# A change to a kernel

A Trainium2 kernel in raw Bass. Each change is traced through the code before it is run; then its result is given, and at the end why.

## The inputs

From the reference program:

~~~python
kernel_name = 'mk_prb_d1_jaxref_r8_0222c1'
~~~

The reference program's inputs, by name, type and shape:

~~~text
L0_attn_q_input: float32 [4, 512, 256]
L0_attn_Wq: float32 [256, 256]
L0_attn_bq: float32 [256]
L0_attn_Wk: float32 [16, 256]
L0_attn_bk: float32 [16]
L0_attn_Wv: float32 [16, 256]
L0_attn_bv: float32 [16]
L0_attn_Wo: float32 [256, 256]
L0_attn_bo: float32 [256]
L0_ffn_w_router: float32 [256, 32]
L0_ffn_corr_bias: float32 [32]
L0_ffn_gate_w: float32 [32, 256, 176]
L0_ffn_up_w: float32 [32, 256, 176]
L0_ffn_down_w: float32 [32, 176, 256]
L0_ffn_sh_gate_w: float32 [256, 352]
L0_ffn_sh_up_w: float32 [256, 352]
L0_ffn_sh_down_w: float32 [352, 256]
~~~

## The kernel

This version passes the check below. Parts that the changes do not touch are left out, as marked.

~~~python
from contextlib import ExitStack
import numpy as np
import concourse.bass as bass
from concourse import mybir
F32 = mybir.dt.float32
BF16 = mybir.dt.bfloat16
F16 = mybir.dt.float16
U32 = mybir.dt.uint32
I32 = mybir.dt.int32
ALU = mybir.AluOpType
ACT = mybir.ActivationFunctionType
AX = mybir.AxisListType.X
P = 128
B, T, D = 4, 512, 256
NTOK = B * T
NT = NTOK // P
IT = T // P
KC = D // P
NH, HD = 16, 16
E, M = 32, 176
MC = M // 2
G, GE = 8, 4
TOPK = 6
K0 = 64
VRK = K0 + HD
LAST = 2
NPB = 3
NOB = 5
WCOL = KC * 2 * M + 2 * D
GU = KC * 2 * M
SUB = 2
SR = P // SUB
NSLOT = ((NTOK * TOPK) // SR + E - 1 + SUB - 1) // SUB
FULL = NTOK + P
ROUNDS = NSLOT // 2
assert NSLOT % 2 == 0
TOKEN = D + E
ROW = TOKEN + 4
HUGE = 3e38
BIG = 1e30
EPS = 1e-5
SCALE = 0.25
ST_GROUP = 4
NG = NH // ST_GROUP
NPX = 4
NXN = 8
NXG = 8
NY = 6
AHEAD = 4
NST = 4
S_BANKS, O_BANK, X_BANK = (4, 5), 6, 7
HEADS_SUM = 8
QP, KP = (0, 0, 1, 1, 0, 2), (0, 1, 0, 1, 2, 0)
X_CUTS = ((0, 2), (2, 4), (4, 8), (8, 12), (12, 16))
SH = ((0, P), (P, P), (2 * P, 2 * M - 2 * P))
DIES = ((18, 21), (21, 25), (25, 27), (27, 30), (30, 31), (31, 32))
NPAD = 4
EARLY_ROUTING, EARLY_CLEARS = 10, 18
CLEARED = (NSLOT + NPAD - 1) // NPAD
COPIED = 4
ZEROED = NTOK // (NPAD * P)
INITS = COPIED + SUB * 2 + 2 * (SUB - 1) * ZEROED + IT
NIX = 8
NCP = 2
PIECES = 8
TAIL_ORDER = (0, 1, 3, 2)
ROUND = float(1 << 23)
class Once:
    def __init__(self, eng):
        self.eng, self.top = eng, {}
    def wait_ge(self, sem, value):
        if value > self.top.get(id(sem), 0):
            self.top[id(sem)] = value
            self.eng.wait_ge(sem, value)
class Chain:
    def __init__(self, sem):
        self.sem, self.n = sem, 0
    def mark(self, ins):
        ins.then_inc(self.sem, 1)
        self.n += 1
        return self.n
class Plan:
    def __init__(self):
        self.steps, self.nth, self.kinds = [], {}, {}
        self.used, self.last_of = {}, [None] * 8
        self.count = [0] * 9
        self.before = {}
    def add(self, kind, *args):
        self.kinds[kind] = self.kinds.get(kind, 0) + 1
        self.nth[(kind, *args)] = self.kinds[kind]
        self.steps.append((kind, *args))
    def bank(self, key, *banks, speaker=None):
        self.before[key] = [u for u in dict.fromkeys(self.last_of[k] for k in banks) if u]
        speaker = banks[0] if speaker is None else speaker
        self.count[speaker] += 1
        self.used[key] = (speaker, self.count[speaker])
        for k in banks:
            self.last_of[k] = self.used[key]
def merged(a, b):
    out, j = [], 0
    for i, f in enumerate(a):
        out.append(f)
        upto = len(b) * (i + 1) // len(a)
        out += b[j:upto]
        j = upto
    return out
def proj_steps(*units):
    out = []
    for i in range(len(units) + 2):
        out += [(f"proj{n + 1}", *units[i - n]) for n in range(3) if 0 <= i - n < len(units)]
    return out
def max_steps(b):
    if b == 0:
        return [("maxu", b, i, h0, nh, 2) for i, nh in enumerate((4, 2, 1, 1)) for h0 in range(0, NH, nh * 2)]
    return [("maxu", b, i, h0, nh, 1) for g in range(NG) for i, nh in enumerate((4, 2, 1, 1))
            for h0 in range(g * ST_GROUP, (g + 1) * ST_GROUP, nh)]
def gate_steps(b):
    out = []
    for c in range(len(SH)):
        out += [("gate", b, c), *([("gated", b, c - 1)] if c else []), ("up", b, c)]
    return out + [("gated", b, len(SH) - 1)]
def send_steps(t0, t1):
    out = []
    for t in range(t0, t1):
        out += [("fetch", u) for u in (range(4) if t == 0 else [t + 3]) if u < NT]
        out += [("send", t, k) for k in range(TOPK)]
    return out
def load_steps(e0, e1):
    return [("load", e) for e in range(e0, e1)]
def attend_steps(streams):
    out, late, due = [], None, []
    for b in range(B):
        place, done = 0, [0] * len(streams[b])
        def filler():
            nonlocal place
            place += 1
            for n, (p0, p1, steps) in enumerate(streams[b]):
                upto = max(0, min(len(steps), -(-len(steps) * (place - p0) // (p1 - p0))))
                out.extend(steps[done[n]:upto])
                done[n] = max(done[n], upto)
        for g in range(NG):
            for j in range(IT):
                for half in range(2 if T - j * P > 256 else 1):
                    out.append(("S", b, g, j, half))
                    if half == 0:
                        filler()
                filler()
                out.extend(due[0] if due else [])
                due = due[1:]
                if late is not None:
                    out.append(("PV", *late))
                    if late[2] == IT - 1:
                        due = [[("heads", *late[:2])], []]
                        if late[1] == NG - 1:
                            due += [[("attT", late[0], 0)], [("attT", late[0], 1)]]
                filler()
                late = (b, g, j)
            if b + 2 < B:
                out.append(("stack", b + 2, g))
        assert done == [len(s) for _, _, s in streams[b]], (b, done)
    return out + [("PV", *late)]
def slots_of(j):
    return range(2 * j, 2 * j + 2) if 0 <= j < ROUNDS else ()
def make_plan():
    steps = [("stats", 0), ("stats", 1), ("norm", 0), ("rows_act", 0), ("stats", 2), ("norm", 1), ("rows_act", 1),
             ("stats", 3)]
    first = [(0, KC), (0, 0), (0, 1)]
    steps += [("proj1", *u) for u in first] + [("norm", 2), ("norm", 3), ("rows", 2), ("rows", 3), ("stats", 4), ("stats", 5)]
    steps += [("proj2", *u) for u in first] + [("gate", 0, 0), ("up", 0, 0), ("norm", 4), ("rows", 4), ("stats", 6)]
    steps += [("proj3", *u) for u in first] + [("stack", 0, 0), ("gate", 0, 1), ("up", 0, 1), ("norm", 5), ("rows", 5)]
    steps += [("stats", 7), ("norm", 6), ("rows", 6), ("norm", 7), ("rows", 7), ("gated", 0, 0), ("gated", 0, 1), ("masks",)]
    steps += [("gate", 0, 2), ("up", 0, 2), ("values", 0), ("gated", 0, 2)]
    steps += proj_steps((1, KC), (1, 0), (1, 1)) + [("values", 1), ("stack", 1, 0)]
    clears = [("clear", n) for n in range(CLEARED)]
    routing = [*[("groups", n) for n in range(3)], ("group_max",), *[("gtop", n) for n in range(4)], ("rmask",),
               *[("mtop", n) for n in range(4)], ("combine",), ("totals",), ("ranks",), ("offsets",), ("slot_experts",),
               *[("places", n) for n in range(6)]]
    steps += gate_steps(1)[:7]
    early = proj_steps((2, KC), (3, KC)) + [("values", 2), ("values", 3), ("sigmoid",)]
    later = gate_steps(1)[7:] + proj_steps((2, 0), (2, 1)) + gate_steps(2) + proj_steps((3, 0), (3, 1))
    others = early + merged(later, routing[:EARLY_ROUTING])
    steps += merged(merged(max_steps(0), others), clears[:EARLY_CLEARS])
    last = gate_steps(3)
    steps += [("clamp", 0)] + last[:4] + [("mrows", 0)] + last[4:6] + [("max_out", 0)] + last[6:] + [("warm",)]
    sends = send_steps(0, NT)
    third = len(sends) * 2 // 5
    streams = [
        [(0, 36, max_steps(1) + [("clamp", 1), ("mrows", 1)]), (38, 39, [("max_out", 1)]), (1, 42, routing[EARLY_ROUTING:]),
         (2, 36, merged(merged(clears[EARLY_CLEARS:], [("copy", n) for n in range(COPIED)]),
                        [("zero", n) for n in range(2 * ZEROED)]))],
        [(0, 36, max_steps(2) + [("clamp", 2), ("mrows", 2)]), (38, 39, [("max_out", 2)]), (14, 46, [("down", 0, i) for i in range(IT)]),
         (3, 48, sends[:third]), (8, 48, load_steps(0, DIES[0][0]))],
        [(0, 36, max_steps(3) + [("clamp", 3), ("mrows", 3)]), (38, 39, [("max_out", 3)]), (14, 40, [("down", 1, i) for i in range(IT)]),
         (0, 48, sends[third:2 * third]), (43, 44, load_steps(*DIES[0]))],
        [(14, 26, [("down", 2, i) for i in range(IT)]), (0, 28, sends[2 * third:]), (1, 2, load_steps(*DIES[1])),
         (14, 15, load_steps(*DIES[2])), (27, 28, load_steps(*DIES[3])), (35, 36, load_steps(*DIES[4])),
         (16, 17, [("spread",)]), (20, 21, [("experts",)]), (38, 39, [("first_rows",)]), (46, 47, load_steps(*DIES[5]))],
    ]
    steps += attend_steps(streams)
    steps += [("sa", 0), ("sa", 1), ("heads", B - 1, NG - 1), ("sa", 2), ("sa", 3), ("sb", 0), ("sb", 1),
              ("attT", B - 1, 0), ("attT", B - 1, 1)]
    plan = Plan()
    scores = maxes = singles = firsts = 0
    for kind, *a in steps:
        plan.add(kind, *a)
        if kind == "norm":
            for t in (2 * a[0], 2 * a[0] + 1):
                plan.bank(("norm", t), t % (4 if t < 8 else 2))
        elif kind in ("proj1", "values", "gate", "up"):
            plan.bank(("proj" if kind == "proj1" else kind, *a), 4 + firsts % 4)
            firsts += 1
        elif kind == "maxu" and a[0] == 0:
            plan.bank(("maxu", *a), 2 * (maxes % 2), 2 * (maxes % 2) + 1)
            maxes += 1
        elif kind in ("sa", "sb"):
            plan.bank((kind, *a), 2 * (kind == "sb") + a[0] % 2)
        elif kind in ("maxu", "down", "attT", "totals", "ranks", "experts"):
            plan.bank((kind, *a), S_BANKS[singles % 2])
            singles += 1
        elif kind in ("mrows", "heads"):
            plan.bank((kind, *a), X_BANK)
        elif kind == "S":
            plan.bank(("S", *a), 2 * (scores % 2), 2 * (scores % 2) + 1)
            scores += 1
        elif kind == "PV" and a[2] == 0:
            plan.bank(("O", a[0], a[1]), O_BANK, speaker=HEADS_SUM)
    for j in range(1, ROUNDS + 1):
        for i in slots_of(j + 1):
            plan.bank(("sa", i), i % 2)
        for i in slots_of(j - 1):
            plan.bank(("sc", i), 4 + i % 2)
        for i in slots_of(j):
            plan.bank(("sb", i), 2 + i % 2)
        for i in slots_of(j - 1):
            plan.bank(("sd", i), 6 + i % 2)
    for n in range(IT // 2):
        plan.bank(("tail", n), n)
    return plan
def build(nc, x, first, proj, tables, shared, sdn, wts, out):
    plan = make_plan()
    nth, used, before = plan.nth, plan.used, plan.before
    with ExitStack() as ctx:
        def sb(name, shape, dt=F32):
            return ctx.enter_context(nc.sbuf_tensor(name, shape, dt))
        def sbv(name, shape, dt=F32):
            return sb(name, shape, dt)[tuple(slice(None) for _ in shape)]
        def sem(name):
            return ctx.enter_context(nc.semaphore(name))
        def sems(name, n):
            return [sem(f"{name}{i}") for i in range(n)]
        weights = sb("weights", [P, E * WCOL])
        top = [E * WCOL - 37288]
        def carve(shape, dt=F32, parts=P):
            n = int(np.prod(shape))
            words = (n * mybir.dt.size(dt) + 31) // 32 * 8
            v = weights[0:parts, top[0]:top[0] + words]
            top[0] += words
            if dt != F32:
                v = v.bitcast(dt)
            v = v[:, 0:n]
            names = "abcd"[:len(shape)]
            if len(shape) > 1:
                v = v.rearrange(f"p ({' '.join(names)}) -> p {' '.join(names)}", **dict(zip(names, shape)))
            return v
        def parted(whole, shapes):
            at, views = 0, []
            for shape in shapes:
                n = int(np.prod(shape))
                v = whole[:, at:at + n]
                views.append(v.rearrange("p (a b) -> p a b", b=shape[-1]) if len(shape) > 1 else v)
                at += n
            assert at == whole.shape[1]
            return views
        xnT = sb("xnT", [P, KC, NTOK])
        attT = sb("attT", [P, KC, NTOK])
        first_sb = sb("first_sb", [P, P + 8 + SUB + 1 + E])
        id_sb, col_sb, sub_sb, part_sb, iota_sb = parted(first_sb, ((P,), (8,), (SUB,), (1,), (E,)))
        ecol = sbv("ecol", [P, SUB])
        shared_sb = sb("shared_sb", [P, D + KC * D + KC * 4 * M])
        bo_sb, wo_sb, sgu_sb = parted(shared_sb, ((D,), (KC, D), (KC, 4 * M)))
        last_hidden = sbv("last_hidden", [P, len(SH), T])
        first_k = sbv("first_k", [P, T], BF16)
        mask_sb = sbv("mask_sb", [P, 5, P], BF16)
        sdn_sb = sb("sdn_sb", [P, len(SH), D])
        posu = sbv("posu", [P, NT, 8], U32)
        stage = sbv("stage", [P, NST, ROW])
        v_sb = sbv("v_sb", [P, NT, 2 * HD])
        mx = sbv("mx", [P, 2, NH, IT])
        mrow = sbv("mrow", [P, 3, P])
        slot_rows = mrow.rearrange("p a b -> p (a b)")
        spread = slot_rows[:, 0:P]
        erow = slot_rows[0:1, 0:SUB * P].bitcast(I32).rearrange("p (q s) -> p q s", q=SUB)
        eid = slot_rows[:, SUB * P:SUB * P + NSLOT]
        mpart = sbv("mpart", [P, 2, 3, P], BF16)
        lrec = sbv("lrec", [P, 2, IT, ST_GROUP])
        q32 = carve([NPB, T])
        parts_sb = carve([NPB, 3, T], BF16)
        vr_sb = carve([2, T])
        stats = carve([NT, 6])
        mv = carve([NT, 2])
        rstd = carve([NT])
        half_neg = carve([NT])
        sh_act = carve([2, T])
        pexp_first = [carve([2, T]) for _ in range(NPX)]
        proj_sb = carve([KC * D + KC * VRK + KC + 1 + HD + E])
        wq_sb, wvrk_sb, bq_sb, bk_sb, bv_sb, cb_sb = parted(
            proj_sb, ((KC, D), (KC, VRK), (KC,), (1,), (HD,), (E,)))
        tables_sb = carve([E * NT + E * E + 5 * P])
        jc_sb, ltri_sb, masks32 = parted(tables_sb, ((E, NT), (E, E), (5, P)))
        pad_flat = carve([NPAD * ROW])
        pad_sb = pad_flat.rearrange("p (i c) -> p i c", i=NPAD)
        pad_token = pad_flat.bitcast(U32).rearrange("p (i c) -> p i c", i=NPAD)[:, :, TOKEN]
        scores = carve([NT, E])
        sfc = carve([NT, E + 2])
        pairs = carve([6, NT, G])
        gsum = carve([NT, G + 4])
        top8 = carve([NT, 8])
        gsel = carve([NT, G + 4])
        masked = carve([NT, E + 2])
        picked = carve([NT, E + 2])
        sel = carve([NT, E])
        selb = carve([NT, E], BF16)
        comb_flat = carve([NT * (ROW - D)])
        comb = comb_flat.rearrange("p (t e) -> p t e", t=NT)
        comb_token = comb_flat.bitcast(U32).rearrange("p (t e) -> p t e", t=NT)[:, :, E]
        cnt = carve([E])
        cmp_a = carve([E, E])
        ntile = carve([E])
        ends = carve([E])
        offs = carve([E])
        pos = carve([NT, E])
        pos8 = carve([NT, 8])
        ecmp = carve([SUB, E])
        ntile_raw = carve([2, E])
        assert top[0] >= DIES[0][0] * WCOL
        dies = []
        def until(start, *key):
            dies.append((start, top[0], key))
        start = top[0]
        xin = carve([NT, D])
        xin_flat = xin.rearrange("p t d -> p (t d)")
        hidden = [xin_flat[:, n:n + len(SH) * T].rearrange("p (c t) -> p c t", t=T) for n in (0, NT * D // 2)]
        until(start, "down", 1, IT - 1)
        start = top[0]
        qs = [carve([NH, T], BF16)]
        until(start, "S", 2, NG - 1, IT - 1, 0)
        start = top[0]
        ks = [first_k, carve([T], BF16), carve([T], BF16)]
        xn = carve([NXN, D])
        until(start, "attT", 2, 1)
        start = top[0]
        hidden += [carve([len(SH), T]), last_hidden]
        until(start, "down", 2, IT - 1)
        start = top[0]
        qs.append(carve([NH, T], BF16))
        for g in range(NG):
            dies.append((start + g * ST_GROUP * T // 2, start + (g + 1) * ST_GROUP * T // 2, ("S", 3, g, IT - 1, 0)))
        assert top[0] == E * WCOL
        early_rows = attT[:, 0, 0:2 * T].rearrange("p (a b) -> p a b", a=2)
        o_sb = [xn[:, 0:4, :].rearrange("p (a b) d -> p a (b d)", a=2)] * (B - 1) + [early_rows]
        att = [xn[:, 4:8, :]] * (B - 1) + [attT[:, 1, 0:2 * T].rearrange("p (a b) -> p a b", a=IT)]
        sgu_flat = sgu_sb.rearrange("p a b -> p (a b)")
        ores = [sgu_flat[:, i * D:(i + 1) * D] for i in range(NOB)]
        pexp_later = [xnT[:, :, i * T:(i + 1) * T] for i in range(NPX)]
        slot_at = [0]
        xflat = xnT[:, :, :].rearrange("p a b -> p (a b)")
        def slot_view(n):
            v = xflat[:, slot_at[0]:slot_at[0] + n]
            slot_at[0] += n
            return v
        xg = [stage[:, i, :] for i in range(NST)] + [slot_view(ROW) for _ in range(NXG - NST)]
        xgT = [slot_view(D).rearrange("p (a b) -> p a b", a=KC) for _ in range(4)]
        sg = [slot_view(M) for _ in range(2)]
        hh = [slot_view(M) for _ in range(2)]
        hT = [slot_view(2 * P).rearrange("p (a b) -> p a b", a=2) for _ in range(2)]
        index = slot_view(NIX).bitcast(U32)
        weight = slot_view(NIX * (E + 1)).rearrange("p (a b) -> p a b", a=NIX)
        assert slot_at[0] <= KC * NTOK
        rows_of_two = [(c, D * i) for c in range(KC) for i in range(IT)]
        ys = [attT[:, c, at:at + D] for c, at in rows_of_two[:NY]]
        second_gu = [attT[:, :, 2 * T:2 * T + 2 * M], sgu_flat[:, 0:GU].rearrange("p (a b) -> p a b", a=KC)]
        second_dn = [sgu_flat[0:MC, GU:GU + 2 * D], attT[0:MC, 1, 2 * D:4 * D]]
        bank = ctx.enter_context(nc.psum_tensor("bank", [P, 8, 512], F32))
        rows_d = nc.dram_tensor("rows_d", [NTOK, ROW], F32).ap()
        q_d = nc.dram_tensor("q_d", [B, 3, D, T], BF16).ap()
        k_d = nc.dram_tensor("k_d", [B, 3, HD, T], BF16).ap()
        xg_d = nc.dram_tensor("xg_d", [CLEARED * NPAD * P, ROW], F32).ap()
        acc_d = [nc.dram_tensor(f"acc_d{i}", [SUB * FULL, D], F32).ap() for i in range(2)]
        x_v = x.rearrange("(t p) d -> p t d", p=P)
        filled, emptied = sems("filled", 8), sems("emptied", 9)
        x_in = sems("x_in", len(X_CUTS))
        first_in, proj_in, tables_in, shared_in, sdn_in = [
            sem(n) for n in ("first_in", "proj_in", "tables_in", "shared_in", "sdn_in")]
# ... lines 394 to 414 left out
        pad_ready, sigmoid_done, silu_done = [sem(n) for n in ("pad_ready", "sigmoid_done", "silu_done")]
        proj_units = [s[1:] for s in plan.steps if s[0] == "proj1"]
        score_units = [s[1:] for s in plan.steps if s[0] == "S"]
        sub_by = {u: "dve" if u[0] == 0 or u[1] == KC else "pool" for u in proj_units}
        sub_nth = {u: sum(sub_by[v] == sub_by[u] for v in proj_units[:i + 1]) for i, u in enumerate(proj_units)}
# ... lines 420 to 423 left out
        def heads_of(j, half):
            if T - j * P > 256:
                return (2 * half, 2 * half + 1), 1
            return (0, 1, 2, 3), 2
        def pexp_of(b, u):
            return (pexp_first if b == 0 else pexp_later)[u % NPX]
        def acc_of(i):
            return i % 2 if i < NSLOT - LAST else 0
        def slot_before(i):
            return next((j for j in range(i - 1, -1, -1) if acc_of(j) == acc_of(i)), None)
        def piece(h):
            return slice(h * NT * D // PIECES, (h + 1) * NT * D // PIECES)
        def part_of(a, q):
            n = SUB * a + q
            return weights[:, n * NT * D:(n + 1) * NT * D]
        def tokens_of(rows, h, n=1):
            b, t = TAIL_ORDER[h // 2], h % 2 * IT // 2
            return rows[b * T:(b + 1) * T, :].rearrange("(p t) d -> p (t d)", t=IT)[:, t * D:(t + n * IT // 2) * D]
        def load_parts(eng, w, q):
            for a in (1, 0):
                last = max(i for i in range(NSLOT) if acc_of(i) == a)
                w.wait_ge(added[last % NY], 16 * (last // NY + 1))
                k, n = used["sd", NSLOT - 1]
                w.wait_ge(filled[k], n)
                for h in range(0, PIECES, a + 1):
                    eng.dma_start(part_of(a, q)[:, h * D * 2:(h + a + 1) * D * 2],
                                  tokens_of(acc_d[a][q * FULL:(q + 1) * FULL], h, a + 1)).then_inc(part_in[a * PIECES + h], 16)
        def sync_program(eng):
# ... lines 452 to 454 left out
            def rows(g):
                w.wait_ge(norm_done, 2 * g + 2)
                s = 2 * g % NXN
                eng.dma_start(rows_d[2 * g * P:(2 * g + 2) * P, 0:D].rearrange("(t p) d -> p t d", p=P),
                              xn[:, s:s + 2, :]).then_inc(row_out[g % 4], 16)
            def split_out(b, c):
                u = (b, c)
                i = qk_nth[u] % NPB
                r, n = (0, P) if c < KC else (K0, HD)
                w.wait_ge(low_done[sub_by[u]], sub_nth[u])
                dst = q_d[b, :, c * P:(c + 1) * P, :] if c < KC else k_d[b]
                eng.dma_start(dst.rearrange("a p t -> p a t"), parts_sb[r:r + n, i]).then_inc(qk_out[i], 16)
# ... lines 467 to 481 left out
            def clear(n):
                w.wait_ge(pad_ready, 1)
                eng.dma_start(xg_d[n * NPAD * P:(n + 1) * NPAD * P, :].rearrange("(p i) c -> p i c", i=NPAD),
                              pad_sb).then_inc(cleared, 16)
            def fetch(t):
                if t == 0:
                    w.wait_ge(comb_out, 16)
                    for i in range(4):
                        w.wait_ge(row_out[i], 32)
                w.wait_ge(sent[t % NST], 16 * TOPK * (t // NST))
                eng.dma_start(stage[:, t % NST, :], rows_d[t * P:(t + 1) * P, :]).then_inc(fetched[t % NST], 16)
# ... lines 493 to 510 left out
            def store(b, i):
                k, n = used["down", b, i]
                t = b * IT + i
                w.wait_ge(emptied[k], n)
                eng.dma_start(acc_d[0][t * P:(t + 1) * P, :], ores[t % NOB]).then_inc(stored[t % NOB], 16)
            def load_rows(i):
                if i < NST:
                    for n in range(NST):
                        w.wait_ge(sent[n], 16 * TOPK * NT // NST)
                elif i < NXG:
                    w.wait_ge(pv_done, B * NG * IT)
                if i >= NXG:
                    k, n = used["sa", i - NXG]
                    w.wait_ge(filled[k], n)
                    w.wait_ge(weight_done, i - NXG + 1)
                eng.dma_start(xg[i % NXG], xg_d[i * P:(i + 1) * P, :]).then_inc(gathered[i % NXG], 16)
            for kind, *a in plan.steps:
                if kind == "rows":
                    rows(*a)
# ... lines 530 to 555 left out
                elif kind == "load":
                    load(*a)
                elif kind == "down":
                    store(*a)
                elif kind == "first_rows":
# ... lines 561 to 569 left out
        def scalar_program(eng):
            w, own = Once(eng), Chain(act_step)
            def load_const(dst, src, done):
                eng.dma_start(dst, src).then_inc(done, 16)
            load_const(first_sb[:, :], first, first_in)
            load_const(proj_sb, proj, proj_in)
            def turned_tokens(g):
                for t in (2 * g, 2 * g + 1):
                    k, n = used["norm", t]
                    w.wait_ge(filled[k], n)
                    eng.copy(xnT[:, :, t * P:(t + 1) * P],
                             bank[:, k, 0:D].rearrange("p (a b) -> p a b", a=KC)).then_inc(emptied[k], 1)
            def rows(g):
                w.wait_ge(norm_done, 2 * g + 2)
                s = 2 * g % NXN
                eng.dma_start(rows_d[2 * g * P:(2 * g + 2) * P, 0:D].rearrange("(t p) d -> p t d", p=P),
                              xn[:, s:s + 2, :]).then_inc(row_out[g % 4], 16)
# ... lines 587 to 609 left out
            def split_mid(b, c):
                i = qk_nth[b, c] % NPB
                r, m = (0, P) if c < KC else (K0, HD)
                w.wait_ge(rest_done[sub_by[b, c]], sub_nth[b, c])
                eng.copy(parts_sb[r:r + m, i, 1, :], q32[r:r + m, i, :]).then_inc(mid_done, 1)
            def logits(b):
                k, n = used["values", b]
                vr = bank[:, k, 0:IT * (HD + E)].rearrange("p (t c) -> p t c", t=IT)
                w.wait_ge(filled[k], n)
                w.wait_ge(values_done, b + 1)
                eng.copy(scores[:, b * IT:(b + 1) * IT, :], vr[:, :, HD:HD + E]).then_inc(emptied[k], 1)
            def sigmoids():
                k, n = used["values", B - 1]
                w.wait_ge(emptied[k], n)
                flat = scores.rearrange("p t e -> p (t e)")
                eng.activation(flat, flat, ACT.Sigmoid).then_inc(sigmoid_done, 1)
            def exps(b, g, j, half):
                k, n = used["S", b, g, j, half]
                u = px_of[b, g, j, half]
                wide = (T - j * P) * heads_of(j, half)[1]
                if b == 0:
                    for i in range(4):
                        w.wait_ge(row_out[i], 32)
                if u >= NPX:
                    w.wait_ge(pv_done, nth[("PV", *score_units[u - NPX][:3])])
                w.wait_ge(filled[k], n)
                eng.activation(pexp_of(b, u)[:, :, 0:wide], bank[:, k:k + 2, 0:wide], ACT.Exp).then_inc(emptied[k], 1)
            def head_rows(b, g):
                at = b * NG + g
                if at >= 2:
                    k2, n2 = used["heads", (at - 2) // NG, (at - 2) % NG]
                    w.wait_ge(filled[k2], n2)
                w.wait_ge(pv_done, nth["PV", b, g, IT - 1])
                eng.copy(o_sb[b][:, g % 2, :], bank[:, O_BANK, :]).then_inc(emptied[HEADS_SUM], 1)
            def turned_heads(b, half):
                k, n = used["attT", b, half]
                w.wait_ge(filled[k], n)
                eng.copy(attT[:, :, b * T + half * 2 * P:b * T + (half + 1) * 2 * P].rearrange("p c (i t) -> p i c t", t=P),
                         bank[:, k, :].rearrange("p (i c t) -> p i c t", i=2, c=KC)).then_inc(emptied[k], 1)
            def max_rows(b):
                w.wait_ge(mpart_done, b + 1)
                for j in range(3):
                    eng.dma_start(qs[b % 2][96 + j:97 + j, :, :].rearrange("p h (i t) -> p (h i) t", t=P),
                                  mpart[0:NH * IT, b % 2, j, :]).then_inc(max_in[b % 2], 16)
            def gate(b, c):
                k, n = used["gate", b, c]
                u = len(SH) * b + c
                m = SH[c][1]
                if u >= 2:
                    k3, n3 = used["up", (u - 2) // len(SH), (u - 2) % len(SH)]
                    w.wait_ge(emptied[k3], n3)
                w.wait_ge(filled[k], n)
                eng.activation(sh_act[0:m, u % 2, :], bank[0:m, k, :], ACT.Silu).then_inc(emptied[k], 1)
            def slot_turned(i):
                k, n = used["sa", i]
                if i >= 4:
                    k2, n2 = used["sb", i - 4]
                    w.wait_ge(filled[k2], n2)
                w.wait_ge(filled[k], n)
                eng.copy(xgT[i % 4], bank[:, k, 0:D].rearrange("p (a b) -> p a b", a=KC)).then_inc(emptied[k], 1)
            def slot_silu(i):
                k, n = used["sb", i]
                if i >= 2:
                    k2, n2 = used["sb", i - 2]
                    w.wait_ge(emptied[k2], n2)
                w.wait_ge(filled[k], n)
                eng.activation(sg[i % 2], bank[:, k, 0:M], ACT.Silu).then_inc(silu_done, 1)
            def slot_turned_hidden(i):
                k, n = used["sc", i]
                if i >= 2:
                    k2, n2 = used["sd", i - 2]
                    w.wait_ge(filled[k2], n2)
                w.wait_ge(filled[k], n)
                eng.copy(hT[i % 2][0:MC], bank[0:MC, k, 0:2 * P].rearrange("p (a b) -> p a b", a=2)).then_inc(emptied[k], 1)
            def slot_scaled(i):
                k, n = used["sd", i]
                w.wait_ge(added[i % NY], 16 * (i // NY))
                w.wait_ge(weight_done, i + 1)
                w.wait_ge(filled[k], n)
                eng.activation(ys[i % NY], bank[:, k, 0:D], ACT.Copy, scale=weight[:, i % NIX, E:]).then_inc(emptied[k], 1)
            for kind, *a in plan.steps:
                if kind == "norm":
                    turned_tokens(*a)
# ... lines 693 to 708 left out
                elif kind == "sigmoid":
                    sigmoids()
                elif kind == "warm":
                    eng.activation(lrec[:, 0, 0, 0:1], col_sb[:, 0:1], ACT.Exp, scale=-1.0)
                elif kind == "S":
# ... lines 714 to 718 left out
                elif kind == "gate":
                    gate(*a)
                elif kind == "max_out":
                    max_rows(*a)
                elif kind == "sa":
# ... lines 724 to 736 left out
        def vector_program(eng):
# ... lines 738 to 741 left out
            def constants_ready():
                w.wait_ge(first_in, 16)
                w.wait_ge(dve_step, 1)
                eng.tensor_copy(pad_token, col_sb[:, 4:8]).then_inc(pad_ready, 1)
            def token_numbers():
                w.wait_ge(tables_in, 16)
                w.wait_ge(pool_ready, 6)
                eng.tensor_scalar(comb_token, jc_sb[:, 0, :], col_sb[:, 0:1], None, ALU.add).then_inc(tokens_ready, 1)
            def statistics(g):
                piece = next(n for n, (t0, t1) in enumerate(X_CUTS) if t0 <= 2 * g < t1)
                w.wait_ge(x_in[piece], 16)
                for t in (2 * g, 2 * g + 1):
                    own.mark(eng.bn_stats(stats[:, t, :], xin[:, t, :]))
                for t in (2 * g, 2 * g + 1):
                    w.wait_ge(dve_step, own.n - 1 + t % 2)
                    ins = eng.bn_aggr(mv[:, t, :], stats[:, t, :])
                ins.then_inc(stats_done, 1)
            def normalize(g):
                for t in (2 * g, 2 * g + 1):
                    if t >= NXN:
                        k, n = used["norm", t - NXN]
                        w.wait_ge(filled[k], n)
                        w.wait_ge(row_out[g % 4], 16)
                    w.wait_ge(stats_done, g + 1)
                    w.wait_ge(rstd_done, g + 1)
                    eng.tensor_scalar(xn[:, t % NXN, :], xin[:, t, :], mv[:, t, 0:1], rstd[:, t:t + 1],
                                      ALU.subtract, ALU.mult).then_inc(norm_done, 1)
            def split_rest(b, c):
                i, u = qk_nth[b, c] % NPB, qk_nth[b, c]
                r, m = (0, P) if c < KC else (K0, HD)
                q3 = q32[r:r + m, i, :]
                w.wait_ge(high_done, u + 1)
                eng.tensor_tensor(q3, q3, parts_sb[r:r + m, i, 0, :], ALU.subtract).then_inc(rest_done["dve"], 1)
            def split_low(b, c):
                i, u = qk_nth[b, c] % NPB, qk_nth[b, c]
                r, m = (0, P) if c < KC else (K0, HD)
                w.wait_ge(mid_done, u + 1)
                eng.tensor_tensor(parts_sb[r:r + m, i, 2, :], q32[r:r + m, i, :], parts_sb[r:r + m, i, 1, :],
                                  ALU.subtract).then_inc(low_done["dve"], 1)
            def values(b):
                k, n = used["values", b]
                vr = bank[:, k, 0:IT * (HD + E)].rearrange("p (t c) -> p t c", t=IT)
                w.wait_ge(pool_ready, 2)
                w.wait_ge(filled[k], n)
                eng.tensor_tensor(v_sb[:, b * IT:(b + 1) * IT, 0:HD], vr[:, :, 0:HD],
                                  bv_sb.unsqueeze(1).to_broadcast([P, IT, HD]), ALU.add).then_inc(values_done, 1)
            def maximum(b, i, h0, nh, pair):
                k, n = used["maxu", b, i, h0, nh, pair]
                if b >= 2:
                    k2, n2 = used["mrows", b - 2]
                    w.wait_ge(filled[k2], n2)
                w.wait_ge(filled[k], n)
                wide = nh * (i + 1) * P
                eng.tensor_reduce(
                    mx[:, b % 2, h0:h0 + nh * pair, i].rearrange("p (k h) -> p k h", k=pair),
                    bank[:, k:k + pair, 0:wide].rearrange("p k (h s) -> p k h s", h=nh), AX, ALU.max).then_inc(emptied[k], 1)
            def clamp(b):
                k, n = used[max_steps(b)[-1]]
                w.wait_ge(emptied[k], n)
                eng.tensor_scalar(mx[:, b % 2], mx[:, b % 2], -BIG / 10, -1.0, ALU.max, ALU.mult).then_inc(clamp_done, 1)
            def max_parts(b):
                k, n = used["mrows", b]
                i, rows = b % 2, NH * IT
                w.wait_ge(filled[k], n)
# ... lines 806 to 832 left out
            def top(src, dst, done, quarter):
                ts = range(IT * quarter, IT * quarter + IT)
                for t in ts:
                    own.mark(eng.max(top8[:, t, :], src[:, t, :]))
                w.wait_ge(dve_step, own.n)
                for t in ts:
                    ins = eng.match_replace(dst[:, t, :], top8[:, t, :], src[:, t, :], HUGE)
                ins.then_inc(done, 1)
            def counts():
                k, n = used["totals",]
                w.wait_ge(filled[k], n)
                eng.tensor_reduce(cnt, bank[:, k, :].rearrange("p (t e) -> p e t", e=E), AX, ALU.add).then_inc(emptied[k], 1)
            def ranks():
                k, n = used["ranks",]
                w.wait_ge(filled[k], n)
                eng.tensor_copy(pos, bank[:, k, :].rearrange("p (t e) -> p t e", e=E)).then_inc(emptied[k], 1)
                k, n = used["totals",]
                w.wait_ge(emptied[k], n)
                own.mark(eng.tensor_scalar(ntile_raw[:, 0], cnt, (SR - 1) / 2, 1.0 / SR, ALU.add, ALU.mult))
                w.wait_ge(dve_step, own.n)
                own.mark(eng.tensor_scalar(ntile_raw[:, 1], ntile_raw[:, 0], ROUND, None, ALU.add))
                w.wait_ge(dve_step, own.n)
                eng.tensor_scalar(ntile, ntile_raw[:, 1], -ROUND, None, ALU.add).then_inc(ntile_done, 1)
            def slot_experts():
                w.wait_ge(ends_ready, 1)
                w.wait_ge(first_in, 16)
                for q in range(SUB):
                    ins = eng.tensor_scalar(ecmp[:, q], ends, sub_sb[:, q:q + 1], None, ALU.is_le)
                own.mark(ins)
                w.wait_ge(dve_step, own.n)
                own.mark(eng.tensor_reduce(ecol[:, 0:SUB], ecmp, AX, ALU.add))
                w.wait_ge(dve_step, own.n)
                eng.tensor_scalar(ecol[:, 0:SUB], ecol[:, 0:SUB], float(E - 1), None, ALU.min).then_inc(slot_experts_done, 1)
            def spread_experts():
                w.wait_ge(slot_experts_done, 1)
                eng.tensor_copy(spread.rearrange("p (q r) -> p q r", q=SUB),
                                ecol[:, 0:SUB].unsqueeze(2).to_broadcast([P, SUB, SR])).then_inc(spread_ready, 1)
            def expert_numbers():
                k, n = used["experts",]
                w.wait_ge(filled[k], n)
                eng.tensor_copy(erow, bank[0:1, k, 0:SUB * P].rearrange("p (q s) -> p q s", q=SUB))
                eng.tensor_copy(eid, bank[:, k, SUB * P:SUB * P + NSLOT]).then_inc(emptied[k], 1)
            def places(n):
                k6 = slice(0, TOPK)
                if 1 <= n < 5:
                    w.wait_ge(places_ready, 1)
                    for t in range(IT * (n - 1), IT * n):
                        ins = eng.max(pos8[:, t, :], pos[:, t, :])
                    own.mark(ins)
                elif n == 5:
                    w.wait_ge(dve_step, own.n)
                    eng.tensor_scalar(posu[:, :, k6], pos8[:, :, k6], -1.0, None, ALU.add).then_inc(places_done, 1)
            def gated(b, c):
                (k, n), (k2, n2) = used["gate", b, c], used["up", b, c]
                m, u = SH[c][1], len(SH) * b + c
                w.wait_ge(emptied[k], n)
                w.wait_ge(filled[k2], n2)
                eng.tensor_tensor(hidden[b][0:m, c, :], sh_act[0:m, u % 2, :], bank[0:m, k2, :],
                                  ALU.mult).then_inc(emptied[k2], 1)
            def with_bias(b, i):
                k, n = used["down", b, i]
                t = b * IT + i
                w.wait_ge(stored[t % NOB], 16 * (t // NOB))
                w.wait_ge(shared_in, 16)
                w.wait_ge(filled[k], n)
                eng.tensor_tensor(ores[t % NOB], bank[:, k, 0:D], bo_sb, ALU.add).then_inc(emptied[k], 1)
            def slot_gated(i):
                k, n = used["sb", i]
                if i >= 2:
                    k2, n2 = used["sc", i - 2]
                    w.wait_ge(filled[k2], n2)
                w.wait_ge(silu_done, i + 1)
                eng.tensor_tensor(hh[i % 2], sg[i % 2], bank[:, k, M:2 * M], ALU.mult).then_inc(emptied[k], 1)
            def slot_weight(i):
                w.wait_ge(gathered[i % NXG], 16 * (i // NXG + 1))
                if i >= NIX:
                    w.wait_ge(added[(i - NIX) % NY], 16 * ((i - NIX) // NY + 1))
                eng.tensor_scalar(index[:, i % NIX:i % NIX + 1], xg[i % NXG][:, TOKEN:TOKEN + 1].bitcast(U32),
                                  part_sb, None, ALU.add)
                own.mark(eng.scalar_tensor_tensor(weight[:, i % NIX, 0:E], iota_sb, eid[:, i:i + 1],
                                                  xg[i % NXG][:, D:TOKEN], ALU.is_equal, ALU.mult))
                w.wait_ge(dve_step, own.n)
                eng.tensor_reduce(weight[:, i % NIX, E:], weight[:, i % NIX, 0:E], AX, ALU.add).then_inc(weight_done, 1)
            second = {}
            def second_gate_up(i):
                if i == 0:
                    k2, n2 = used["experts",]
                    w.wait_ge(emptied[k2], n2)
                    k2, n2 = used["down", B - 2, IT - 1]
                    w.wait_ge(filled[k2], n2)
                    for t in range((B - 1) * IT):
# ... lines 924 to 931 left out
            def second_down(i):
                if i == 1:
                    k, n = used["attT", B - 1, 1]
                    w.wait_ge(filled[k], n)
                if i >= NCP:
                    k, n = used["sd", i - NCP]
                    w.wait_ge(filled[k], n)
                eng.tensor_copy(second_dn[i % NCP], weights[0:MC, bass.ds(second[i] * WCOL + GU, 2 * D)]
                                ).then_inc(second_dn_done, 1)
            for kind, *a in plan.steps:
                if kind == "stats":
                    statistics(*a)
# ... lines 944 to 951 left out
                elif kind == "maxu":
                    maximum(*a)
                elif kind == "clamp":
                    clamp(*a)
                elif kind == "mrows":
                    max_parts(*a)
                elif kind == "heads":
# ... lines 959 to 986 left out
                elif kind == "gated":
                    gated(*a)
                elif kind == "down":
                    with_bias(*a)
                elif kind == "sa" and a[0] < 2:
# ... lines 992 to 1006 left out
            def add_parts(a, h):
                w.wait_ge(part_in[a * PIECES + h // (a + 1) * (a + 1)], 16 * SUB)
                return eng.tensor_tensor(part_of(a, 0)[:, piece(h)], part_of(a, 0)[:, piece(h)], part_of(a, 1)[:, piece(h)], ALU.add)
# ... lines 1010 to 1021 left out
        def gpsimd_program(eng):
# ... lines 1023 to 1026 left out
            def deviations(g):
                ts = slice(2 * g, 2 * g + 2)
                w.wait_ge(stats_done, g + 1)
                own.mark(eng.tensor_scalar(rstd[:, ts], mv[:, ts, 1], EPS, None, ALU.add))
                w.wait_ge(pool_ready, 1)
                w.wait_ge(pool_step, own.n)
                eng.tensor_tensor(rstd[:, ts], rstd[:, ts], half_neg[:, ts], ALU.pow).then_inc(rstd_done, 1)
            def split_rest(b, c):
                i, u = qk_nth[b, c] % NPB, qk_nth[b, c]
                w.wait_ge(high_done, u + 1)
                eng.tensor_tensor(q32[:, i, :], q32[:, i, :], parts_sb[:, i, 0, :],
                                  ALU.subtract).then_inc(rest_done["pool"], 1)
            def split_low(b, c):
                i, u = qk_nth[b, c] % NPB, qk_nth[b, c]
                w.wait_ge(mid_done, u + 1)
                eng.tensor_tensor(parts_sb[:, i, 2, :], q32[:, i, :], parts_sb[:, i, 1, :],
                                  ALU.subtract).then_inc(low_done["pool"], 1)
            def group_pairs(n):
                if n == 0:
                    w.wait_ge(sigmoid_done, 1)
                    w.wait_ge(proj_in, 16)
                    w.wait_ge(pool_ready, 6)
                    own.mark(eng.tensor_tensor(sfc[:, :, 0:E], scores, cb_sb.unsqueeze(1).to_broadcast([P, NT, E]), ALU.add))
                    w.wait_ge(pool_step, own.n)
                for i, (a, c) in enumerate((((0, 1), (0, 2)), ((0, 3), (1, 2)), ((1, 3), (2, 3)))[n]):
                    eng.tensor_tensor(pairs[:, 2 * n + i], grp[:, :, :, a], grp[:, :, :, c], ALU.add).then_inc(pairs_ready, 1)
            def group_mask():
                w.wait_ge(gtop_done, 4)
                own.mark(eng.tensor_scalar(gsel[:, :, 0:G], gsel[:, :, 0:G], HUGE, None, ALU.is_ge))
                w.wait_ge(pool_step, own.n)
                own.mark(eng.tensor_scalar(gsel[:, :, 0:G], gsel[:, :, 0:G], -1.0, BIG, ALU.add, ALU.mult))
                w.wait_ge(pool_step, own.n)
                eng.tensor_tensor(masked[:, :, 0:E].rearrange("p t (g k) -> p t g k", k=GE), grp,
                                  gsel[:, :, 0:G].unsqueeze(3).to_broadcast([P, NT, G, GE]), ALU.add).then_inc(masked_ready, 1)
            def combine():
                w.wait_ge(mtop_done, 4)
                own.mark(eng.tensor_scalar(sel, picked[:, :, 0:E], HUGE, None, ALU.is_ge))
                w.wait_ge(pool_step, own.n)
                eng.tensor_copy(selb, sel).then_inc(selb_ready, 1)
                eng.tensor_tensor(comb[:, :, 0:E], sel, scores, ALU.mult).then_inc(comb_ready, 1)
            def offsets():
                w.wait_ge(ntile_done, 1)
                eng.tensor_tensor(cmp_a, ltri_sb, ntile.unsqueeze(1).to_broadcast([P, E, E]), ALU.mult).then_inc(below_ready, 1)
                w.wait_ge(below_done, 1)
                eng.tensor_tensor(ends, offs, ntile, ALU.add).then_inc(ends_ready, 1)
                eng.tensor_scalar(offs, offs, float(SR), 1.0, ALU.mult, ALU.add).then_inc(offs_ready, 1)
            def places():
                k, n = used["ranks",]
                w.wait_ge(emptied[k], n)
                w.wait_ge(offs_ready, 1)
                own.mark(eng.tensor_tensor(pos, pos, offs.unsqueeze(1).to_broadcast([P, NT, E]), ALU.add))
                w.wait_ge(pool_step, own.n)
                eng.tensor_tensor(pos, pos, sel, ALU.mult).then_inc(places_ready, 1)
            pace = 0
            def send(t, k):
                if t == 0 and k == 0:
                    w.wait_ge(cleared, 16 * CLEARED)
                    w.wait_ge(places_done, 1)
                w.wait_ge(fetched[t % NST], 16 * (t // NST + 1))
                w.wait_ge(pv_done, pace)
                eng.indirect_dma_start(
                    out=xg_d[:, :], out_offset=bass.IndirectOffsetOnAxis(ap=posu[:, t, k:k + 1], axis=0),
                    in_=stage[:, t % NST, :], in_offset=None).then_inc(sent[t % NST], 16)
            for kind, *a in plan.steps:
                if kind == "stats":
                    if a[0] == 1:
# ... lines 1093 to 1132 left out
        def tensor_program(eng):
            w = Once(eng)
            def turn_tokens(g):
                w.wait_ge(first_in, 16)
                for t in (2 * g, 2 * g + 1):
                    k, n = used["norm", t]
                    for k2, n2 in before["norm", t]:
                        w.wait_ge(emptied[k2], n2)
                    w.wait_ge(norm_done, t + 1)
                    for c in range(KC):
                        ins = eng.transpose(bank[:, k, c * P:(c + 1) * P], xn[:, t % NXN, c * P:(c + 1) * P], id_sb)
                    ins.then_inc(filled[k], 1)
# ... lines 1145 to 1158 left out
            def turn_values(b):
                k, n = used["values", b]
                for k2, n2 in before["values", b]:
                    w.wait_ge(emptied[k2], n2)
                k2, n2 = used["proj", b, KC]
                w.wait_ge(emptied[k2], n2)
                for i in range(IT):
                    ins = eng.transpose(bank[:, k, i * (HD + E):(i + 1) * (HD + E)],
                                        vr_sb[0:HD + E, b % 2, i * P:(i + 1) * P], id_sb[0:HD + E, 0:HD + E])
                ins.then_inc(filled[k], 1)
# ... lines 1169 to 1186 left out
            def turn_max(b):
                k, n = used["mrows", b]
                for k2, n2 in before["mrows", b]:
                    w.wait_ge(emptied[k2], n2)
                w.wait_ge(clamp_done, b + 1)
                eng.transpose(bank[0:NH * IT, k, 0:P], mx[:, b % 2].rearrange("p h i -> p (h i)"),
                              id_sb).then_inc(filled[k], 1)
# ... lines 1194 to 1225 left out
            def turn_heads(b, g):
                k, n = used["heads", b, g]
                k2, n2 = used["O", b, g]
                for k3, n3 in before["heads", b, g]:
                    w.wait_ge(emptied[k3], n3)
                w.wait_ge(emptied[k2], n2)
                for i in range(IT):
                    ins = eng.transpose(bank[:, k, i * P:(i + 1) * P], o_sb[b][:, g % 2, i * P:(i + 1) * P], id_sb)
                ins.then_inc(filled[k], 1)
            def turn_attention(b, half):
                k, n = used["attT", b, half]
                for k2, n2 in before["attT", b, half]:
                    w.wait_ge(emptied[k2], n2)
                k2, n2 = used["heads", b, NG - 1]
                w.wait_ge(emptied[k2], n2)
                for i in range(2 * half, 2 * half + 2):
                    for c in range(KC):
                        ins = eng.transpose(bank[:, k, ((i % 2) * KC + c) * P:((i % 2) * KC + c + 1) * P],
                                            att[b][:, i, c * P:(c + 1) * P], id_sb)
                ins.then_inc(filled[k], 1)
            def totals():
                k, n = used["totals",]
                for k2, n2 in before["totals",]:
                    w.wait_ge(emptied[k2], n2)
                w.wait_ge(selb_ready, 1)
                eng.matmul(bank[:, k, :], mask_sb[:, 4, :], selb2, start=True, stop=True).then_inc(filled[k], 1)
# ... lines 1252 to 1262 left out
            def expert_row():
                k, n = used["experts",]
                for k2, n2 in before["experts",]:
                    w.wait_ge(emptied[k2], n2)
                w.wait_ge(spread_ready, 1)
                for q in range(SUB):
                    eng.matmul(bank[0:1, k, q * P:(q + 1) * P], ecol[:, q:q + 1], id_sb, start=True, stop=True)
                eng.transpose(bank[:, k, SUB * P:(SUB + 1) * P], spread, id_sb).then_inc(filled[k], 1)
# ... lines 1271 to 1281 left out
            def shared_rows(b, tokens, out_rows, first):
                for c, (_, m) in enumerate(SH):
                    k2, n2 = used["up", b, c]
                    w.wait_ge(emptied[k2], n2)
                    eng.matmul(out_rows, hidden[b][0:m, c, tokens], sdn_sb[0:m, c, :],
                               start=first and c == 0, stop=False, skip_group_check=True)
            def attended_rows(b, tokens, out_rows):
                k2, n2 = used["attT", b, 1]
                w.wait_ge(emptied[k2], n2)
                for c in range(KC):
                    ins = eng.matmul(out_rows, attT[:, c, b * T:(b + 1) * T][:, tokens], wo_sb[:, c, :],
                                     start=False, stop=(c == KC - 1), skip_group_check=True)
                return ins
            def down(b, i):
                k, n = used["down", b, i]
                for k2, n2 in before["down", b, i]:
                    w.wait_ge(emptied[k2], n2)
                w.wait_ge(sdn_in, 16)
                tokens = slice(i * P, (i + 1) * P)
                shared_rows(b, tokens, bank[:, k, 0:D], True)
                attended_rows(b, tokens, bank[:, k, 0:D]).then_inc(filled[k], 1)
            def last_down(n):
                k, m = used["tail", n]
                for k2, n2 in before["tail", n]:
                    w.wait_ge(emptied[k2], n2)
                for i in range(2):
                    tokens = slice(2 * n + i, T, IT)
                    shared_rows(B - 1, tokens, bank[:, k, i * D:(i + 1) * D], i == 0)
                    ins = attended_rows(B - 1, tokens, bank[:, k, i * D:(i + 1) * D])
                ins.then_inc(filled[k], 1)
            def slot_turn(i):
                k, n = used["sa", i]
                for k2, n2 in before["sa", i]:
                    w.wait_ge(emptied[k2], n2)
                w.wait_ge(gathered[i % NXG], 16 * (i // NXG + 1))
                for c in range(KC):
                    ins = eng.transpose(bank[:, k, c * P:(c + 1) * P], xg[i % NXG][:, c * P:(c + 1) * P], id_sb)
                ins.then_inc(filled[k], 1)
# ... lines 1320 to 1340 left out
            def slot_turn_hidden(i):
                k, n = used["sc", i]
                for k2, n2 in before["sc", i]:
                    w.wait_ge(emptied[k2], n2)
                k2, n2 = used["sb", i]
                w.wait_ge(emptied[k2], n2)
                for c in range(2):
                    ins = eng.transpose(bank[0:MC, k, c * P:(c + 1) * P], hh[i % 2][:, c * MC:(c + 1) * MC], id_sb)
                ins.then_inc(filled[k], 1)
            def slot_down(i):
# ... lines 1351 to 1363 left out
                ins.then_inc(filled[k], 1)
            for kind, *a in plan.steps:
                if kind == "norm":
                    turn_tokens(*a)
# ... lines 1368 to 1371 left out
                elif kind == "maxu":
                    scores_by_row(*a)
                elif kind == "mrows":
                    turn_max(*a)
                elif kind == "S":
# ... lines 1377 to 1389 left out
                elif kind in ("gate", "up"):
                    gate_up(kind, *a)
                elif kind == "down":
                    down(*a)
                elif kind == "sa":
                    slot_turn(*a)
# ... lines 1396 to 1414 left out
def chunked(a, k):
    return np.ascontiguousarray(a.reshape(k, a.shape[0] // k, -1).transpose(1, 0, 2))
def side_by_side(*parts):
    return np.concatenate([p.reshape(P, -1) for p in parts], 1)
# ... lines 1419 to 1436 left out
def kernel(**inputs):
# ... lines 1438 to 1440 left out
    def rows(v):
        return np.broadcast_to(v, (P, v.shape[0]))
# ... lines 1443 to 1447 left out
    arrays = dict(
        x=a["q_input"].reshape(NTOK, D),
        first=side_by_side(c["ident"], c["col"]),
        proj=side_by_side(chunked(a["Wq"].reshape(NH, HD, D).transpose(1, 0, 2).reshape(D, D).T, KC),
# ... lines 1452 to 1454 left out
                          np.tile(a["bk"], P // HD), rows(a["bv"]), rows(a["corr_bias"])),
# ... lines 1456 to 1461 left out
    args = [nc.dram_tensor(k, v.shape, mybir.dt.from_np(v.dtype), kind="ExternalInput").ap()
            for k, v in arrays.items()]
    y = nc.dram_tensor("out_y", (NTOK, D), F32, kind="ExternalOutput").ap()
# ... lines 1465 to 1468 left out
~~~

## The check

Each version is built for the chip and then run in the instruction-level simulator with its race detector on. The run must end, and the outputs must be finite and agree with the reference within bounds. A version can fail by a data race, a semaphore race, a deadlock, NaN or inf, wrong values, a read of memory that it has not written, or a refusal by the build. The simulator fills memory that was never written with NaN and refuses most reads of bytes that still belong to an earlier tile.

## Change 1, to the kernel above

~~~diff
--- before.py
+++ after.py
@@ -181,16 +181,16 @@
     others = early + merged(later, routing[:EARLY_ROUTING])
     steps += merged(merged(max_steps(0), others), clears[:EARLY_CLEARS])
     last = gate_steps(3)
-    steps += [("clamp", 0)] + last[:4] + [("mrows", 0)] + last[4:6] + [("max_out", 0)] + last[6:] + [("warm",)]
+    steps += [("clamp", 0)] + last[:2] + [("mrows", 0)] + last[2:4] + [("max_out", 0)] + last[4:] + [("warm",)]
     sends = send_steps(0, NT)
     third = len(sends) * 2 // 5
     streams = [
-        [(0, 36, max_steps(1) + [("clamp", 1), ("mrows", 1)]), (38, 39, [("max_out", 1)]), (1, 42, routing[EARLY_ROUTING:]),
+        [(0, 36, max_steps(1) + [("clamp", 1)]), (37, 38, [("mrows", 1)]), (39, 40, [("max_out", 1)]), (1, 42, routing[EARLY_ROUTING:]),
          (2, 36, merged(merged(clears[EARLY_CLEARS:], [("copy", n) for n in range(COPIED)]),
                         [("zero", n) for n in range(2 * ZEROED)]))],
-        [(0, 36, max_steps(2) + [("clamp", 2), ("mrows", 2)]), (38, 39, [("max_out", 2)]), (14, 46, [("down", 0, i) for i in range(IT)]),
+        [(0, 36, max_steps(2) + [("clamp", 2)]), (37, 38, [("mrows", 2)]), (39, 40, [("max_out", 2)]), (14, 46, [("down", 0, i) for i in range(IT)]),
          (3, 48, sends[:third]), (8, 48, load_steps(0, DIES[0][0]))],
-        [(0, 36, max_steps(3) + [("clamp", 3), ("mrows", 3)]), (38, 39, [("max_out", 3)]), (14, 40, [("down", 1, i) for i in range(IT)]),
+        [(0, 36, max_steps(3) + [("clamp", 3)]), (37, 38, [("mrows", 3)]), (39, 40, [("max_out", 3)]), (14, 40, [("down", 1, i) for i in range(IT)]),
          (0, 48, sends[third:2 * third]), (43, 44, load_steps(*DIES[0]))],
         [(14, 26, [("down", 2, i) for i in range(IT)]), (0, 28, sends[2 * third:]), (1, 2, load_steps(*DIES[1])),
          (14, 15, load_steps(*DIES[2])), (27, 28, load_steps(*DIES[3])), (35, 36, load_steps(*DIES[4])),
~~~

### Trace

1. Diff, in order.
   - Hunk line 1, pre-attention schedule: `("mrows", 0)` moves from after `last[:4]` to after `last[:2]`, and `("max_out", 0)` from after `last[:6]` to after `last[:4]`. It touches bank X_BANK = 7, `filled[7]`, `emptied[7]`, `mpart_done`, `mx`, `mpart` and qs rows 96 to 98.
   - Stream lines for b = 0, 1, 2: `mrows` leaves the (0, 36) stream for (37, 38), and `max_out` goes from (38, 39) to (39, 40). The maxu/clamp stream is one item shorter. S_BANKS alternation, bank 7 and `mrow`/`mpart` are touched.

2. Contents of `last = gate_steps(3)`. For c=0: gate(3,0), up(3,0). For c=1: gate(3,1), gated(3,0), up(3,1). For c=2: gate(3,2), gated(3,1), up(3,2). Then gated(3,2), nine items in all.
   - Old order: clamp, gate(3,0), up(3,0), gate(3,1), gated(3,0), mrows(0), up(3,1), gate(3,2), max_out(0).
   - New order: clamp, gate(3,0), up(3,0), mrows(0), gate(3,1), gated(3,0), max_out(0), up(3,1).
   So mrows(0) now precedes gated(3,0).

3. Which bank does up(3,0) hold? `plan.bank(..., 4 + firsts % 4)` counts proj1, values, gate and up. Before `last` there are 12 proj1 units (4 batches of 3), 4 values, and 18 gate/up for batches 0 to 2, which makes 34. `merged` drops nothing, since its final `upto` is `len(b)`. Then gate(3,0) has firsts = 34, bank 6. up(3,0) has firsts = 35, bank 4 + 3 = 7. gate(3,1) has 36, bank 4.
   The uses of bank 7 up to there are firsts 3, 7, ..., 35, nine of them. norm takes banks 0 to 3 and maxu with b = 0 takes banks 0 to 3, so neither adds to it. Hence `used["up", 3, 0] = (7, 9)`.

4. What does mrows(0) wait for? `plan.bank((kind, *a), X_BANK)` sets `before["mrows", 0] = [(7, 9)]` and `used["mrows", 0] = (7, 10)`. In `turn_max`, TensorE runs `w.wait_ge(emptied[k2], n2)`, here emptied[7] >= 9, before the transpose that does `.then_inc(filled[k], 1)`.

5. Who gives the ninth increment of emptied[7]? It is the reader of up(3,0), which is `gated(3, 0)` on VectorE: `eng.tensor_tensor(hidden[b][0:m, c, :], ..., bank[0:m, k2, :], ALU.mult).then_inc(emptied[k2], 1)`. ScalarE's `gate` increments only `emptied[k]` of the gate's own bank, 6. The eight earlier uses give one increment each, so the value stays at 8 until gated(3,0) runs.

6. Where does VectorE stand? Its loop follows `plan.steps`. After clamp(0), the gate/up steps carry no printed vector branch, and then comes `elif kind == "mrows": max_parts(*a)`. `max_parts` opens with `k, n = used["mrows", b]` and `w.wait_ge(filled[k], n)`: filled[7] >= 10. Filled[7] reaches 9 with up(3,0); the tenth increment is the transpose of turn_max(0). That transpose waits on emptied[7] = 9, and gated(3,0) sits behind `max_parts(0)` in VectorE's in-order stream. TensorE stops at 8 of 9, VectorE at 9 of 10. That is a closed cycle.

7. Could anything break the cycle? In the old order gated(3,0) preceded max_parts(0), so the ninth increment came first. The rest of `max_parts` is left out, but its filled wait is printed before the omission. `gate_up` is partly left out, yet a filled increment from it for up(3,0) is already counted. Later bank-7 users, such as up(3,2), come after mrows on TensorE. `Once` omits a wait only for a value already waited for, and the plan's ninth release was not waited for earlier. The cycle stands.

8. Attention streams, briefly. Each (g, j) has three fillers, so place 38 is the second filler of g=3, j=0 and place 40 the first of j=1. heads(b, 1) lies after place 29 and heads(b, 2) after place 41, so mrows keeps its position between them on bank 7. `max_out` at 40 still follows `mrows` at 38 and precedes the next batch's S. The final `done` assertion is met, since upto reaches 1 at those places. `maximum` with b >= 2 still waits for mrows(b-2), which lies earlier. `spread`, which aliases `mrow`, is written in batch 3, after max_parts(3). The maxu list for b=1 is 44 steps plus clamp, and its shifted alternation on banks 4 and 5 is recorded by the same `bank` calls. Nothing fails in this part.

9. Weighing. The stream moves look harmless. The pre-attention move creates a TensorE/VectorE cycle over bank 7 on every schedule, before any attention step. The forecast is a deadlock.

Verdict before the run: it deadlocks (chance of passing: 2 in 100).

### Result

The version deadlocked.

~~~text
DeadlockException: Deadlock detected!
simulate(): machine quiescent with 18 timeline(s) still parked — deadlock:
  core 0 I-153: parked on SemWait { wait: SyncWait { sync_type: semaphore, id: 229, ant_name: Some("comb_ready"), wait_mode: sem_ge_imm, wait_value: Some(1), wait_reg: None }, receive_overhead_ns: 0 }
  core 0 I-2699: parked on SemWait { wait: SyncWait { sync_type: semaphore, id: 107, ant_name: Some("filled7"), wait_mode: sem_ge_imm, wait_value: Some(10), wait_reg: None }, receive_overhead_ns: 7 }
  core 0 I-6591: parked on SemWait { wait: SyncWait { sync_type: semaphore, id: 227, ant_name: Some("mtop_done"), wait_mode: sem_ge_imm, wait_value: Some(4), wait_reg: None }, receive_overhead_ns: 35 }
[cut]
~~~

## Trying a fix

Steps 4 to 6 found this fault. The message's wait on `filled7` for 10 is `max_parts(0)` of step 6, waiting for the transpose that `gated(3, 0)` must release. The `comb_ready` and `mtop_done` waits fit routing held up behind it; the message is cut there.

~~~diff
--- before.py
+++ after.py
@@ -182,5 +182,5 @@
     steps += merged(merged(max_steps(0), others), clears[:EARLY_CLEARS])
     last = gate_steps(3)
-    steps += [("clamp", 0)] + last[:2] + [("mrows", 0)] + last[2:4] + [("max_out", 0)] + last[4:] + [("warm",)]
+    steps += [("clamp", 0)] + last[:2] + [last[3], ("mrows", 0), last[2], ("max_out", 0)] + last[4:] + [("warm",)]
     sends = send_steps(0, NT)
     third = len(sends) * 2 // 5
~~~

`gated(3, 0)` now precedes `max_parts(0)` on VectorE and needs only `gate(3, 0)` and `up(3, 0)`, both earlier, so `emptied[7]` reaches 9. All nine items of `last` remain, and gate and up keep their order, hence their banks. `up(3, 2)` still takes bank 7 after `mrows`. The risk is a fault among the moved attention steps or left-out lines that the deadlock hid; their plan order looks consistent, so a pass is likely. Chance of passing: 88 in 100.

The patched version passed the check.

The run confirms that the patched schedule, with the stream moves, ends with right values in the simulator; the patched version was not run on a chip. The patch cures the fault by moving only `gated(3, 0)`, ahead of `mrows`. It gives up that order alone: `mrows` still precedes `gate(3, 1)`. No run tested the stream moves alone. The printed `combine` waits for `mtop_done` at 4 before it raises `comb_ready`; the wait on `comb_ready` and the calls that raise `mtop_done` are in left-out lines, so the tie to the held-up VectorE is inferred.

## Why change 1 failed

The rule comes from the code: both engines follow `plan.steps` in order, so where VectorE itself runs the step that releases the bank for `mrows`, that step has to stand before `mrows`, since `max_parts` waits there for the transpose. Before the change, `last[:4]` ended with `gated(3,0)` and kept that order. A chip would hang too (not run): the Trainium skill's page on debugging hangs names an unsatisfiable set of semaphore waits as a cause.

The trace in hindsight. The real cause was reached. Step 6 decided it, on the counts of steps 3 to 5, which recount correctly.

Step 5 takes one release per earlier use of bank 7, partly from left-out lines such as those that read the `proj1` banks; the message's 10 fits the count of uses, and the pass of the patched version fits the releases. Step 7 calls `gate_up` partly left out; none of its body is printed, only its call, so that `up(3, 0)` raises `filled7` once is taken from the plan's count.

The open doubt about the stream moves in step 8 is settled for the simulator. The patched version keeps (37, 38) for `mrows` and (39, 40) for `max_out`. The trace named no second fault, and the run of the patched version showed none.

To carry over. When a step is moved earlier in a plan shared by in-order engines, find the previous user of its PSUM bank and the step that releases it. If the engine that will wait for the moved step's result also runs that release, check that the release comes first there; if another engine runs it, check that nothing before the release waits, directly or through others, for the moved step.
